# A change to a kernel

A Trainium2 kernel in Tile for eight cores. Each change is traced through the code before it is run; then its result is given, and at the end why.

## The inputs

From the reference program:

~~~python
kernel_name = 'mk_sandwich_d2_jaxref_r8_98d689'
~~~

The reference program's inputs, by name, type and shape, before any split over the cores:

~~~text
L0_attn_batch: bfloat16 [16, 512, 128]
L0_attn_W_qkv: bfloat16 [128, 384]
L0_attn_u_qkv: bfloat16 [384]
L0_attn_sigma_qkv: bfloat16 [1]
L0_attn_W_proj: bfloat16 [128, 128]
L0_attn_u_proj: bfloat16 [128]
L0_attn_sigma_proj: bfloat16 [1]
L0_ffn_W_gate: bfloat16 [128, 8]
L0_ffn_W1: bfloat16 [8, 128, 512]
L0_ffn_b1: bfloat16 [8, 512]
L0_ffn_W2: bfloat16 [8, 512, 128]
L0_ffn_b2: bfloat16 [8, 128]
L1_attn_Wq: bfloat16 [128, 128]
L1_attn_bq: bfloat16 [128]
L1_attn_Wk: bfloat16 [128, 128]
L1_attn_bk: bfloat16 [128]
L1_attn_Wv: bfloat16 [128, 128]
L1_attn_bv: bfloat16 [128]
L1_attn_Wo: bfloat16 [128, 128]
L1_attn_bo: bfloat16 [128]
L1_attn_pos_emb: bfloat16 [1, 8, 125]
L1_ffn_Win: bfloat16 [128, 64]
L1_ffn_bin_: bfloat16 [64]
L1_ffn_W1: bfloat16 [64, 16]
L1_ffn_b1: bfloat16 [64, 16]
L1_ffn_W2: bfloat16 [64, 16]
L1_ffn_b2: bfloat16 [64]
L1_ffn_Wout: bfloat16 [64, 128]
L1_ffn_bout: bfloat16 [128]
~~~

## The kernel

This version passes the check below. Parts that the changes do not touch are left out, as marked.

~~~python
import contextlib
import re
import numpy as np
import concourse.bass as bass
from concourse import mybir
A = mybir.ActivationFunctionType
O = mybir.AluOpType
X = mybir.AxisListType.X
f32, bf, f16 = mybir.dt.float32, mybir.dt.bfloat16, mybir.dt.float16
PSUM = bass.MemoryType.PSUM
RG = [list(range(8))]
EPS = 1e-5
S8 = 8.0 ** -0.5
SAFE = 80.0
def input_shard_spec():
    return {"L0_attn_batch": (("core_a", "core_b", "hbm"), None, None)}
def _consts():
    p = np.arange(128)
    c = {}
    c["ident"] = np.eye(128)
    col = np.arange(64)
    c["sel"] = ((p[:, None] // 32 == col[None] // 16) & (p[:, None] % 16 == 15 - 2 * (col[None] % 8) - col[None] // 8 % 2)).astype(float)
    c["perm"] = ((p[:, None] % 16 == p[None] // 8) & (7 - p[:, None] // 16 == p[None] % 8)).astype(float)
    c["seg"] = (np.arange(512)[None] % 16 > 0) * np.ones((128, 1))
    c["hb"] = (p[:, None] // 8 == np.arange(16)[None]).astype(float)
    q = np.arange(512)
    src = 64 * (q // 16 % 2) + 16 * (q // 128) + q % 16
    c["wsel"] = (p[:, None] == src[None]).astype(float)
    cm = np.arange(1024)
    c["mm"] = np.zeros((128, 1024))
    c["mm"][:64] = (np.arange(64)[:, None] == cm[None] // 16).astype(float)
    off, parts, o = {}, [], 0
    for k, v in c.items():
# ... lines 34 to 36 left out
    c16 = np.concatenate(parts, 1).astype(np.float16)
    m4 = (p[:, None] // 8 % 4 == np.arange(4)[None]).astype(float)
    m8 = (p[:, None] // 8 % 8 == np.arange(8)[None]).astype(float)
    ma = (p[:, None] // 32 == np.arange(4)[None]).astype(float)
    mv = (p[:, None] // 16 % 4 == np.arange(4)[None]).astype(float)
    me = (p[:, None] // 16 % 2 == np.arange(2)[None]).astype(float)
    mh = (p[:, None] // 64 == np.arange(2)[None]).astype(float)
    c32 = np.concatenate([m4, m8, ma, mv, me, mh], 1).astype(np.float32)
    return c16, off, c32
def _shape_rearrange(shape, pat, sizes):
    l, r = (re.findall(r"\([^)]*\)|\w+", s) for s in pat.split("->"))
    dims = dict(sizes)
    for n, g in zip(shape, l):
        names = g.strip("()").split()
        known = 1
        miss = None
        for a in names:
            if a in dims:
                known *= dims[a]
            else:
                miss = a
        if miss is not None:
            dims[miss] = n // known
    out = []
    for g in r:
        k = 1
        for a in g.strip("()").split():
            k *= dims[a]
        out.append(k)
    return out
BETA = {'attn0': -407.6, 'attn1': -619.6, 'attn2': 50.8, 'attn3': 187.7,
    'post0': -348.0, 'post1': -307.6, 'post2': 42.3, 'post3': 366.5, 'moe0': 37.3, 'moe1': 99.2, 'moe2': 5.0, 'moe3': 266.2, 'l10': 65.1, 'l11': -231.9, 'l12': -26.6, 'l13': 2.8, 'ffn0': -291.8, 'ffn1': 17.5, 'ffn2': -236.1, 'ffn3': 68.9, 'first': -206.6, 'prep1': 289.3, 'prep2': 141.4}
class Root:
    def __init__(self, pool, shape, dtype, name, tag=None, bufs=1, psum=False, real=None):
        self.pool, self.shape, self.dtype, self.name, self.tag, self.bufs, self.psum = pool, list(shape), dtype, name, tag, bufs, psum
        self.real = real
        self.acc = []
        self.avail = 0.0
        self.uses = 0
        self.end = 0.0
        self.alloc = real is not None
        self.fill = False
    def get(self):
        if self.real is None:
            self.real = self.pool.tile(self.shape, self.dtype, name=self.name, tag=self.tag or self.name, bufs=self.bufs)
        return self.real
    @property
    def root(self):
        return self
    def __getitem__(self, idx):
        return Lz(self, (), self.shape, None, False)[idx]
class Lz:
    def __init__(self, root, chain, shape, box, bc):
        self.root, self.chain, self.shape, self.box, self.bc = root, chain, list(shape), box, bc
    def _n(self, step, shape, box=None, bc=False):
        return Lz(self.root, self.chain + (step,), shape, box or self.box, self.bc or bc)
    def __getitem__(self, idx):
        if not isinstance(idx, tuple):
# ... lines 95 to 105 left out
    def rearrange(self, pat, **sizes):
        return self._n(("rearrange", (pat,), sizes), _shape_rearrange(self.shape, pat, sizes))
    def unsqueeze(self, a):
        s = list(self.shape)
        s.insert(a, 1)
        return self._n(("unsqueeze", (a,), {}), s)
    def to_broadcast(self, shape):
        return self._n(("to_broadcast", (shape,), {}), shape, bc=self.shape[-1] != shape[-1])
    def partition_size(self):
        return self.shape[0]
    def free_size(self):
        n = 1
        for s in self.shape[1:]:
            n *= s
        return n
    def res(self):
        x = self.root.get()
        for m, a, k in self.chain:
            x = getattr(x, m)(*a, **k)
        return x
def _res(x):
    return x.res() if isinstance(x, Lz) else x
def _over(a, b):
    return all(p < s and r < q for (p, q), (r, s) in zip(a, b))
class Gate:
    def __init__(self, root):
        self.root = Gate.Only()
        self.root.acc = [root.acc[-1]]
    class Only:
        pass
class Op:
    __slots__ = ("alts", "reads", "writes", "deps", "succ", "n", "cp", "chunk", "start", "end", "eng", "emit", "lat", "roots", "ready", "left", "undo", "t")
class Rec:
    XLAT = 0.22
    SLAT = 0.14
    def __init__(self):
        self.ops = []
        self.chunk = 0
        self.after = ()
        self.buf = None
    @contextlib.contextmanager
    def group(self):
        self.buf = []
        yield
        b, self.buf = self.buf, None
        fs = [a[1] for a, _, _ in b]
        def emit():
            for f in fs:
                f()
        ns = sum((a[3] for a, _, _ in b), ())
        self.add([("P", emit, sum(a[2] for a, _, _ in b), ns, sum(a[4] for a, _, _ in b))], [x for _, r, _ in b for x in r], [x for _, _, w in b for x in w])
    def add(self, alts, reads, writes, lat=0.0):
        o = Op()
        o.alts, o.lat, o.chunk, o.succ, o.cp = alts, lat, self.chunk, [], 0.0
        deps = {p for ap in self.after for box, p, w in ap.root.acc if w}
        for ap in reads:
            for box, p, w in ap.root.acc:
                if w and _over(box, ap.box):
                    deps.add(p)
        for ap in writes:
            for box, p, w in ap.root.acc:
                if _over(box, ap.box):
                    deps.add(p)
        o.undo = [(r, list(r.acc)) for r in {id(ap.root): ap.root for ap in list(reads) + list(writes)}.values()]
        for ap in reads:
            ap.root.acc.append((ap.box, len(self.ops), False))
        for ap in writes:
            r = ap.root
            if not (r.acc and len(alts) == 1 and alts[0][0] == "P"):
                r.acc = [t for t in r.acc if not all(a <= p and q <= b for (p, q), (a, b) in zip(t[0], ap.box))]
            r.acc.append((ap.box, len(self.ops), True))
        o.deps = deps
        o.roots = list({id(ap.root): ap.root for ap in list(reads) + list(writes)}.values())
        for r in o.roots:
            r.uses += 1
# ... lines 181 to 183 left out
    def drop(self):
        o = self.ops.pop()
        for r, acc in o.undo:
            r.acc = acc
            r.uses -= 1
        return o.alts
    def tie(self):
        first, drains = {}, {}
        for o in self.ops:
            for r in o.roots:
                if r.psum and r.tag == "ps":
                    first.setdefault(id(r), (r, o))
                    if o.alts[0][0] != "P":
                        drains.setdefault(id(r), []).extend(x for x in o.roots if x.tag and not x.psum and x is not r)
        for k, (r, o) in first.items():
            for x in drains.get(k, ()):
                if x not in o.roots:
                    o.roots.append(x)
                    x.uses += 1
    def schedule(self, beta, engs, fill=None):
# ... lines 204 to 207 left out
        for o in reversed(ops):
            c = min(a[2] for a in o.alts)
            o.cp = c + o.lat + max((ops[s].cp + (Rec.SLAT if ops[s].alts[0][0] == o.alts[0][0] else Rec.XLAT) for s in o.succ), default=0.0)
        key = {o.n: o.cp + beta.get(o.chunk, 0.0) for o in ops}
        free = {e: 0.0 for e in engs}
# ... lines 213 to 222 left out
        for o in ops:
            for r in o.roots:
                if r.tag and r.real is not None and id(r) not in pre:
                    pre.add(id(r))
                    r.alloc = True
                    slots[(id(r.pool), r.tag)].pop()
        TICK, PH, NEED = 3.4133, 2.02, 3300
        cols = {}
        def pe(t, ns):
            k = int((t + PH) / TICK)
            r = 1950.0 if cols.get(k - 1, 0) >= NEED else 1200.0
            return k, sum(max(n / r + 0.002, 0.027) for n in ns)
        rem_pe = {}
        for o in ops:
# ... lines 237 to 242 left out
        def mark(o):
            o.ready = {}
            for a in o.alts:
                e = a[0]
                t = max([r.avail for r in o.roots], default=0.0)
                for d in o.deps:
                    p = ops[d]
                    t = max(t, p.end + p.lat + ((0.0 if e == "P" else Rec.SLAT) if p.eng == e else Rec.XLAT))
                o.ready[e] = t
            o.left = -1 if any(r.tag and not r.alloc for r in o.roots) else 0
            return o
# ... lines 254 to 352 left out
def _aps(args, kw):
    out, w = [], []
    for i, a in enumerate(args):
        if isinstance(a, Lz):
            (w if i == 0 else out).append(a)
    for k, a in kw.items():
        if isinstance(a, Lz):
            (w if k in ("out", "accum_out") else out).append(a)
    return out, w
def _cost(e, m, reads, writes):
# ... lines 363 to 372 left out
    if e == "A":
        return n * 0.000833 + (0.051 if reads[0].root.psum else 0.093) + 0.093 * ptr
    if e == "G":
        return n * {"tensor_tensor": 0.00195, "memset": 0.0003, "tensor_copy": 0.0013}.get(m, 0.00093 if m == "tensor_scalar" else 0.00105) + 0.06 + 0.06 * ptr
    big = any(a.root.dtype == f32 for a in [x for x in reads if x.free_size() > 1] + writes)
    base = 0.065 + 0.067 * ptr + (0.06 if m == "scalar_tensor_tensor" and ps else 0.0)
    if m in ("tensor_reduce", "bn_stats", "max", "bn_aggr"):
        n = reads[0].free_size()
        rate = 1.0
# ... lines 382 to 398 left out
    return n / rate / 960 + base
class Eng:
    def __init__(self, rec, e, eng):
        self.rec, self.e, self.eng = rec, e, eng
    def __getattr__(self, m):
        def f(*args, **kw):
            reads, writes = _aps(args, kw)
            fn = getattr(self.eng, m)
            emit = lambda: fn(*[_res(a) for a in args], **{k: _res(a) for k, a in kw.items()})
            c = _cost(self.e, m, reads, writes)
            a = (self.e, emit, c) if self.e != "P" else (self.e, emit) + c
            if self.rec.buf is not None:
                self.rec.buf.append((a, reads, writes))
                return
            return self.rec.add([a], reads, writes)
        return f
class Pool:
    def __init__(self, pool, psum=False, eager=False, bufs=1):
        self.pool, self.psum, self.eager, self.bufs = pool, psum, eager, bufs
    def tile(self, shape, dtype, name, tag=None, bufs=None):
        if self.eager:
            if tag:
                r = Root(self.pool, shape, dtype, name, tag, 1, self.psum)
                return r
            return Root(self.pool, shape, dtype, name, None, 1, self.psum, self.pool.tile(shape, dtype, name=name))
        return Root(self.pool, shape, dtype, name, tag or name, bufs or self.bufs, self.psum)
def kernel(tc, ins, outs):
    nc = tc.nc
    rec = Rec()
    V, S, G, T = (Eng(rec, e, x) for e, x in (("V", nc.vector), ("A", nc.scalar), ("G", nc.gpsimd), ("P", nc.tensor)))
    D = nc.sync
# ... lines 430 to 436 left out
    sbp = tc.tile_pool(name="sb", bufs=1)
    sb = Pool(sbp.__enter__(), eager=True)
    wkp = tc.tile_pool(name="wk", bufs=2)
    wk = Pool(wkp.__enter__(), bufs=2)
    psp = tc.tile_pool(name="ps", bufs=1, space=PSUM)
    pp = Pool(psp.__enter__(), psum=True)
    xs = [sb.tile([128, 2, 128], bf, name=f"xs{i}") for i in range(4)]
    xin = ins["L0_attn_batch"].rearrange("b (i p) d -> i p b d", p=128)
    dma_t = [0.0]
    def ld(t, src):
        D.dma_start(out=t.res(), in_=src)
        n = 1
        for k in t.shape:
            n *= k
        dma_t[0] += max(0.36, 2 * n / 190e3)
        t.root.avail = dma_t[0] + 2.1
    ld(xs[0][:], xin[0])
    wqkv = sb.tile([128, 384], bf, name="wqkv")
    ld(wqkv[:], ins["L0_attn_W_qkv"][:, :])
    uq = sb.tile([128, 384], bf, name="uq")
    ld(uq[:], ins["L0_attn_u_qkv"][:].unsqueeze(0).to_broadcast([128, 384]))
    c16 = sb.tile([128, nid], f16, name="c16")
    ld(c16[:], c16d[:, :])
    c32 = sb.tile([128, 24], f32, name="c32")
    ld(c32[:], c32d[:, :])
    sg2 = sb.tile([128, 2], bf, name="sg2")
    ld(sg2[:, 0:1], ins["L0_attn_sigma_qkv"][:].unsqueeze(0).to_broadcast([128, 1]))
    for i in range(1, 4):
        ld(xs[i][:], xin[i])
    wp = sb.tile([128, 128], bf, name="wp")
    ld(wp[:], ins["L0_attn_W_proj"][:, :])
    up = sb.tile([128, 128], bf, name="up")
    ld(up[:], ins["L0_attn_u_proj"][:].unsqueeze(0).to_broadcast([128, 128]))
    ld(sg2[:, 1:2], ins["L0_attn_sigma_proj"][:].unsqueeze(0).to_broadcast([128, 1]))
    wg = sb.tile([128, 8], bf, name="wg")
    ld(wg[:], ins["L0_ffn_W_gate"][:, :])
    b2 = sb.tile([8, 128], bf, name="b2")
    ld(b2[:], ins["L0_ffn_b2"][:, :])
    w1 = sb.tile([128, 8, 512], bf, name="w1")
    w1l = sb.tile([128, 8, 512], bf, name="w1l", tag="big")
    w1x = sb.tile([128, 8, 512], f16, name="w1x")
    w2 = sb.tile([128, 8, 4, 128], bf, name="w2")
    ld(w1[:], ins["L0_ffn_W1"].rearrange("e d h -> d e h"))
    ld(w1l[:], ins["L0_ffn_W1"][:, 127:128, :].rearrange("e o h -> o e h").to_broadcast([128, 8, 512]))
    nc.gpsimd.dma_start(out=w1x[127:128].res(), in_=ins["L0_ffn_b1"][:, :].unsqueeze(0))
    ld(w2[:], ins["L0_ffn_W2"].rearrange("e (c h) d -> h e c d", h=128))
    w1q = sb.tile([128, 3, 128], bf, name="w1q")
    bqk = sb.tile([128, 3], bf, name="bqk")
# ... lines 485 to 487 left out
    pe = sb.tile([128, 17], bf, name="pe")
    ld(pe[:], ins["L1_attn_pos_emb"][:, :, 0:17].to_broadcast([16, 8, 17]))
    wo = sb.tile([128, 128], bf, name="wo")
    ld(wo[:], ins["L1_attn_Wo"][:, :])
    bo = sb.tile([128, 128], bf, name="bo")
    ld(bo[:], ins["L1_attn_bo"][:].unsqueeze(0).to_broadcast([128, 128]))
    win = sb.tile([128, 2, 64], bf, name="win")
    ld(win[:, 0], ins["L1_ffn_Win"][:, :])
    ld(win[:, 1], ins["L1_ffn_Win"][127:128, :].to_broadcast([128, 64]))
    fr = sb.tile([64, 2, 16], bf, name="fr")
    ld(fr[:, 0], ins["L1_ffn_b1"][:, :])
    ld(fr[:, 1], ins["L1_ffn_W1"][:, :])
    fbn = sb.tile([64, 1], bf, name="fbn")
    ld(fbn[:], ins["L1_ffn_bin_"][:].unsqueeze(1))
    b2c = sb.tile([64, 1], bf, name="b2c")
    ld(b2c[:], ins["L1_ffn_b2"][:].unsqueeze(1))
    wout = sb.tile([64, 128], bf, name="wout")
    ld(wout[:], ins["L1_ffn_Wout"][:, :])
    bout = sb.tile([128, 128], bf, name="bout")
    ld(bout[:], ins["L1_ffn_bout"][:].unsqueeze(0).to_broadcast([128, 128]))
    nc.scalar.preload_act_table_set("natural_log_exp_and_others")
    cc16 = lambda k: c16[:, off[k][0] : off[k][1]]
    ident, sel, perm, seg, hb, wsel = (cc16(k) for k in ("ident", "sel", "perm", "seg", "hb", "wsel"))
    m4, m8, ma, mv4, me2, mh2 = c32[:, 0:4], c32[:, 4:12], c32[:, 12:16], c32[:, 16:20], c32[:, 20:22], c32[:, 22:24]
    nb = sb.tile([128, 16], f32, name="nb")
    for n in range(16):
        G.memset(nb[:, n : n + 1], -float(n))
    epst = sb.tile([128, 1], f32, name="epst")
    V.memset(epst[:], EPS)
    zero = sb.tile([128, 512], bf, name="zero")
    V.memset(zero[:], 0.0)
    one = sb.tile([1, 128], f16, name="one")
    V.memset(one[:], 1.0)
    o16 = sb.tile([16, 128], f16, name="o16")
    V.memset(o16[:], 1.0)
    gsm = sb.tile([128, 2], f32, name="gsm")
    xo1s = [sb.tile([128, 256], f16, name=f"xo1{i}") for i in range(2)]
    for t in xo1s:
        G.memset(t[:], 1.0)
    def wt(name, dt=f32, n=512):
        return pp.tile([128, n], dt, name=name, tag="ps", bufs=4)
    def acc(name, shape, tag):
        return pp.tile(shape, f32, name=name, tag="acc", bufs=2)
    def sct(name, shape, tag="sc"):
        return pp.tile(shape, f32, name=name, tag="ps", bufs=4)
    def mmx(out, l, r, start=True, stop=True, **k):
        T.matmul(out, l, r, start=start, stop=stop, skip_group_check=True, **k)
    def both(*fs):
        alts = []
        for f in fs[:-1]:
            f()
            alts += rec.drop()
        fs[-1]()
        rec.ops[-1].alts = alts + rec.ops[-1].alts
    def scaled(o, x, m, engs="VGA"):
        f = {
            "V": lambda: V.tensor_scalar(o, x, m, 1.0, O.mult, O.mult),
            "G": lambda: G.tensor_scalar(o, x, m, 1.0, O.mult, O.mult),
            "A": lambda: S.mul(o, x, m),
        }
        both(*[f[e] for e in engs])
    def relu(o, ps):
        both(lambda: S.activation(o, ps, A.Relu), lambda: V.tensor_scalar(o, ps, 0.0, None, O.max))
    def copy(o, ps):
        both(lambda: S.copy(o, ps), lambda: V.tensor_copy(o, ps))
    def after(*aps):
        rec.after = aps
    def zstart(ps_ap, *aps):
        after(*aps)
        mmx(ps_ap, zero[:, 0:128], zero[:, 0 : ps_ap.free_size()], stop=False)
        after()
    def rstd(var_ap, tag):
        l = wk.tile([128, 2], f32, name="lnv", tag="lnv" + tag)
        S.activation(l[:], var_ap, A.Ln, bias=epst[:])
        r = wk.tile([128, 2], f32, name="rst", tag="rst" + tag)
        S.activation(r[:], l[:], A.Exp, scale=-0.5)
        return r
    def ln_stats(srcs, tag):
        st = wk.tile([128, 2, 6], f32, name="st", tag="st" + tag)
        mv = wk.tile([128, 2, 2], f32, name="mv", tag="mv" + tag)
        for i in range(2):
            V.bn_stats(st[:, i], srcs[i])
            V.bn_aggr(mv[:, i], st[:, i])
        return mv, rstd(mv[:, :, 1], tag)
    def ln_apply(dst, srcs, tag):
        mv, r = ln_stats(srcs, tag)
        nm = wk.tile([128, 2], f32, name="nm", tag="nm" + tag)
        V.scalar_tensor_tensor(nm[:], mv[:, :, 0], -1.0, r[:], O.mult, O.mult)
        for i in range(2):
            both(
                lambda: S.activation(dst[:, i], srcs[i], A.Identity, bias=nm[:, i : i + 1], scale=r[:, i : i + 1]),
                lambda: V.tensor_scalar(dst[:, i], srcs[i], r[:, i : i + 1], nm[:, i : i + 1], O.mult, O.add),
            )
    def ln_residual(dst, ys, xsrc, tag, centered=True):
        mv, r = ln_stats(ys, tag)
        if not centered:
            nm = wk.tile([128, 2], f32, name="nm", tag="nm" + tag)
            V.scalar_tensor_tensor(nm[:], mv[:, :, 0], -1.0, r[:], O.mult, O.mult)
        for i in range(2):
            x = xsrc[i]
            if not centered:
                xm = wk.tile([128, 128], f32, name="xm", tag="xm" + tag, bufs=2)
                both(
                lambda: G.tensor_scalar(xm[:], x, nm[:, i : i + 1], None, O.add),
                lambda: S.activation(xm[:], x, A.Identity, bias=nm[:, i : i + 1]),
                lambda: V.tensor_scalar(xm[:], x, nm[:, i : i + 1], None, O.add),
            )
                x = xm[:]
            V.scalar_tensor_tensor(dst[:, i], ys[i], r[:, i : i + 1], x, O.mult, O.add)
    def center(dst, src, n=128):
        mu = wk.tile([128, 1], f32, name="mu", tag="mu")
        p = src.partition_size()
        V.tensor_reduce(mu[0:p], src, X, O.add)
        V.tensor_scalar(mu[0:p], mu[0:p], -1.0 / 128, None, O.mult)
        V.tensor_scalar(dst, src, mu[0:p], None, O.add)
    def transp(src, tag):
        pt = wt("pt", f16, 256)
        with rec.group():
            for j in range(2):
                T.transpose(pt[:, 128 * j : 128 * j + 128], src[:, j], ident)
        return pt
    k4s = sb.tile([128, 4], f32, name="k4s")
    def pre_a(i):
        xn = wk.tile([128, 2, 128], f16, name="xn")
        ln_apply(xn, [xs[i][:, b] for b in range(2)], "a")
        pt = transp(xn, "a")
        xnT = wk.tile([128, 256], f16, name="xnT")
        copy(xnT[:], pt[:])
        return xnT
    qTs, k4t, vat = [], [], []
    scx = sb.tile([128, 1], f32, name="scx")
    sqs = sb.tile([128, 2, 4, 256], bf, name="sqs", tag="sq")
    unsafe = sb.tile([128, 1], mybir.dt.int32, name="unsafe")
    osx = sb.tile([128, 4, 2, 16, 8], f16, name="osx", tag="ox")
    tri = sb.tile([128, 896], bf, name="tri", tag="tri")
    qTa = sb.tile([128, 4, 2, 128], f16, name="qT")
    k4a = sb.tile([128, 4, 4, 256], f16, name="k4")
    vaa = sb.tile([128, 4, 2, 16, 9], f16, name="va")
    def guard():
        G.memset(osx[:], 0.0)
        G.memset(tri[:], 0.0)
        G.affine_select(tri[:], tri[:], [[-1, 896]], O.is_ge, -1e30, base=384, channel_multiplier=1)
        pn = wt("pn")
        with rec.group():
# ... lines 632 to 634 left out
        ET = mybir.EngineType
        nmx = sb.tile([128, 2, 16], f32, name="nmx")
        V.tensor_reduce(nmx[:], pn[:, 0:256].rearrange("p (k g h) -> p k h g", k=2, h=16), X, O.max)
        nmc = sb.tile([128, 2, 16], f16, name="nmc")
        V.tensor_scalar(nmc[:], nmx[:], 60000.0, None, O.min)
# ... lines 640 to 643 left out
        nh = sb.tile([16, 2], f32, name="nh")
        V.tensor_reduce(nh[:], pn2[0:16, :].rearrange("p (k c) -> p k c", k=2), X, O.max)
        bd = sb.tile([16, 1], f32, name="bd")
        V.tensor_scalar(bd[:], nh[:, 0:1], nh[:, 1:2], scx[0:16], O.mult, O.mult)
        fl = sb.tile([16, 1], f16, name="fl")
# ... lines 649 to 652 left out
        pa, pb = (pp.tile([128, 512], f32, name=n, tag="ac", bufs=2) for n in ("gpa", "gpb"))
        rec.chunk = "guard"
        def again():
# ... lines 656 to 662 left out
            with tc.If(flag > 0), tc.tile_critical(sync_engine=ET.DVE):
                sem = tc.alloc_semaphore("again")
                PE, DV, AC = nc.tensor, nc.vector, nc.scalar
                with nc.Fori(0, 4, engines=engs) as i, nc.Fori(0, 2, engines=engs) as b, nc.Fori(0, 4, engines=engs) as m:
                    base = i * (8 * 66) + b * (4 * 66) + m * 66
                    cnt = [0]
                    def step(eng, fs):
                        eng.wait_ge(sem, base + cnt[0])
                        for f in fs:
                            f().then_inc(sem, 1)
                        cnt[0] += len(fs)
# ... lines 674 to 678 left out
                    for g in range(4):
                        rs = slice(32 * g, 32 * g + 32)
                        step(PE, [mm(ps, qs[rs], ks[rs], True, True)])
                        step(DV, [lambda: DV.tensor_tensor(ps, ps, TR[:, bass.ds(i * -128 + 384, 512)], O.add)])
                        step(DV, [lambda: DV.tensor_reduce(n_[:, 0:1], ps, X, O.max)])
                        step(DV, [lambda: DV.tensor_scalar(n_[:, 0:1], n_[:, 0:1], -1.0, None, O.mult)])
                        step(AC, [lambda: AC.activation(E, ps, A.Exp, bias=n_[:, 0:1])])
# ... lines 686 to 690 left out
                    assert cnt[0] == 66, cnt
        rec.add([("X", again, 0.6)], [unsafe[:], tri[:]] + [qTa[:], k4a[:], vaa[:]] + [gsm[:]], [sqs[:], osx[:], pa[:], pb[:]])
    def pre_b(i, xnT):
        pq = wt("pq")
        mmx(pq[:, 0:256], wqkv[:, 0:128], xnT[:])
        mmx(pq[:, 256:512], wqkv[:, 128:256], xnT[:])
        copy(qTa[:, i].rearrange("p a b -> p (a b)"), pq[:, 0:256])
        kT = wk.tile([128, 256], f16, name="kT")
        copy(kT[:], pq[:, 256:512])
        pv = wt("pv")
        with rec.group():
            for b in range(2):
                mmx(pv[:, 128 * b : 128 * b + 128], xnT[:, 128 * b : 128 * b + 128], wqkv[:, 256:384])
        G.memset(vaa[:, i, :, :, 8:9], 1.0)
        copy(vaa[:, i, :, :, 0:8], pv[:, 0:256].rearrange("p (b h d) -> p b h d", b=2, h=16))
        for m in range(4):
            scaled(k4a[:, m, i], kT[:], k4s[:, m : m + 1])
        for k, t in enumerate((qTa[:, i].rearrange("p a b -> p (a b)"), kT[:])):
            o = sqs[:, k, i]
            both(lambda: S.activation(o, t, A.Square), lambda: G.tensor_tensor(o, t, t, O.mult), lambda: V.tensor_tensor(o, t, t, O.mult))
    def attn(i):
        opt = acc("ops", [128, 512], "ao")
# ... lines 713 to 716 left out
        for b in range(2):
            for kb in range(i, -1, -1):
                for half in range(2):
                    P = wk.tile([128, 8, 128], f16, name="P", bufs=5)
# ... lines 721 to 730 left out
                    if kb == i:
                        G.affine_select(P[:], P[:], [[0, 8], [1, 128]], O.is_ge, 0.0, base=0, channel_multiplier=-1)
                    with rec.group():
                        for h in range(8):
                            mmx(ops[:, b, 8 * half + h], P[:, h], vaa[:, kb, b, 8 * half + h], start=False, stop=(kb == 0))
                    yield
        osb = wk.tile([128, 2, 16, 8], f16, name="osb")
        rin = wk.tile([128, 2, 16], f32, name="rin")
        V.reciprocal(rin[:], ops[:, :, :, 8])
        V.tensor_tensor(osb[:], ops[:, :, :, 0:8], rin[:].unsqueeze(3).to_broadcast([128, 2, 16, 8]), O.mult)
        osbg[i] = Gate(osb)
        V.copy_predicated(osb[:].rearrange("p b h d -> p (b h d)"), unsafe[:].to_broadcast([128, 256]), osx[:, i].rearrange("p b h d -> p (b h d)"))
        osbs[i] = osb
        yield
    wps = sb.tile([128, 128], f16, name="wps")
    x1s, osbs, osbg, wxs, x2rs, x3s = {}, {}, {}, {}, {}, {}
    def post(i):
# ... lines 748 to 752 left out
        oT = wk.tile([128, 256], f16, name="oT")
        copy(oT[:], pt[:])
        py = wt("py")
        with rec.group():
            for j in range(2):
                mmx(py[:, 128 * j : 128 * j + 128], oT[:, 128 * j : 128 * j + 128], wps[:])
        x1 = sb.tile([128, 2, 128], f32, name=f"x1{i}")
        ln_residual(x1, [py[:, 128 * j : 128 * j + 128] for j in range(2)], [xs[i][:, j] for j in range(2)], "b")
        x1s[i] = x1
        yield
        xn = wk.tile([128, 2, 128], f16, name="xn1")
        ln_apply(xn, [x1[:, j] for j in range(2)], "c")
        pt = transp(xn, "c")
        xnT = wk.tile([128, 256], f16, name="xn1T")
        copy(xnT[:], pt[:])
        xo1 = xo1s[i % 2]
        copy(xo1[0:127], pt[0:127])
        yield
        pg = wt("pg")
        with rec.group():
            for j in range(2):
                mmx(pg[:, 8 * j : 8 * j + 8], xnT[:, 128 * j : 128 * j + 128], wg[:])
        g = wk.tile([128, 2, 8], f32, name="g")
        V.tensor_copy(g[:].rearrange("p a b -> p (a b)"), pg[:, 0:16])
        top = wk.tile([128, 2, 8], f32, name="top")
        for j in range(2):
            V.max(top[:, j], g[:, j])
        msk = wk.tile([128, 2, 8], f32, name="msk")
        V.tensor_tensor(msk[:], g[:], top[:, :, 1:2].to_broadcast([128, 2, 8]), O.is_ge)
        V.tensor_tensor(g[:], g[:], top[:, :, 0:1].to_broadcast([128, 2, 8]), O.subtract)
        e = wk.tile([128, 2, 8], f32, name="e")
        S.activation(e[:], g[:], A.Exp)
        V.tensor_tensor(e[:], e[:], msk[:], O.mult)
        sm = wk.tile([128, 2], f32, name="sm")
        V.tensor_reduce(sm[:], e[:], X, O.add)
        V.reciprocal(sm[:], sm[:])
        w = wk.tile([128, 2, 8], f32, name="w")
        V.scalar_tensor_tensor(w[:], e[:], 0.125, sm[:].unsqueeze(2).to_broadcast([128, 2, 8]), O.mult, O.mult)
        w16 = wk.tile([128, 2, 8], f16, name="w16")
        V.tensor_copy(w16[:], w[:])
        yield
        pw = wt("pw", f16, 256)
        with rec.group():
            for j in range(2):
                T.transpose(pw[0:8, 128 * j : 128 * j + 128], w16[:, j], ident)
        wT = wk.tile([8, 256], f16, name="wT")
        copy(wT[:], pw[0:8, :])
        xwT = wk.tile([128, 8, 256], f16, name="xwT")
        for e2 in range(4):
            pr = wt("prp", f16)
            with rec.group():
                for k in range(2):
                    for j in range(2):
                        T.transpose(pr[:, 256 * k + 128 * j : 256 * k + 128 * j + 128], w16[:, j, 2 * e2 + k : 2 * e2 + k + 1].to_broadcast([128, 128]), ident)
            V.tensor_tensor(
                xwT[:, 2 * e2 : 2 * e2 + 2], pr[:].rearrange("p (k c) -> p k c", k=2), xo1[:].unsqueeze(1).to_broadcast([128, 2, 256]), O.mult
            )
            yield
        wxs[i] = wT, xwT
    def moe(i):
        wT, xwT = wxs[i]
# ... lines 814 to 816 left out
        py = pyt[:, 0:2]
        for j in range(2):
            mmx(py[:, j], wT[:, 128 * j : 128 * j + 128], b2[:], start=False, stop=False)
        for e in range(8):
            hT = wk.tile([128, 4, 256], bf, name="hT", bufs=4)
# ... lines 822 to 834 left out
        x2s = wk.tile([128, 2, 128], bf, name="x2s")
        ln_residual(x2s, [py[:, j] for j in range(2)], [x1s[i][:, j] for j in range(2)], "d", centered=False)
        x2r = sb.tile([128, 2, 128], bf, name=f"x2r{i}")
        def send():
            a, b = x2s[:].res(), x2r[:].res()
            with tc.collective(replica_groups=RG, shared_outs=[b], sems=1) as cc:
                (recv,) = cc.sems
                cc.remote_dma_broadcast_einops(
                    b.rearrange("p j d -> p (j d)"), a.rearrange("p j d -> p (j d)"), remote_sem=recv, rearrange="R (q S) f -> S (R q) f", sizes={"S": 8, "q": 16}
                )
                cc.wait_inc(recv, 16, acquire=[b])
        rec.add([("C", send, 0.5)], [x2s[:]], [x2r[:]], lat=6.0)
        x2rs[i] = x2r
        yield
    def l1(i):
        x2r = x2rs[i]
        xn = wk.tile([128, 2, 128], f16, name="xn3")
# ... lines 852 to 856 left out
        xT = wk.tile([128, 16, 16], f16, name="xn3T")
        xv = xT[:].rearrange("d s (R b) -> d b s R", b=2)
        for b in range(2):
            copy(xv[:, 1 - b], pt[:, 128 * b : 128 * b + 128].rearrange("d (s R) -> d s R", R=8))
        yield
        xR = wk.tile([128, 16, 2, 16], f16, name="xn3R")
        for hh in range(2):
            both(lambda: G.tensor_copy(xR[:, :, hh], xT[:]), lambda: S.copy(xR[:, :, hh], xT[:]), lambda: V.tensor_copy(xR[:, :, hh], xT[:]))
        rhs = xT[:].rearrange("d s b -> d (s b)")
        pq = sct("pq1", [128, 512], "mh" if i == 2 else "sc")
        mmx(pq[:, 0:256], w1q[:, 0], rhs)
        mmx(pq[:, 256:512], w1q[:, 1], rhs)
        qT = wk.tile([128, 16, 16], f16, name="qT1")
        kh = wk.tile([128, 16, 2, 16], f16, name="kT1")
        both(
            lambda: S.activation(qT[:].rearrange("d s b -> d (s b)"), pq[:, 0:256], A.Identity, bias=bqf[:, 0:1]),
            lambda: V.tensor_scalar(qT[:].rearrange("d s b -> d (s b)"), pq[:, 0:256], bqf[:, 0:1], None, O.add),
        )
        for hh in range(2):
            kv = pq[:, 256:512].rearrange("d (s b) -> d s b", b=16)
            both(
                lambda: S.activation(kh[:, :, hh], kv, A.Identity, bias=bqf[:, 1 + hh : 2 + hh], scale=s8m[:, hh : hh + 1]),
                lambda: V.tensor_scalar(kh[:, :, hh], kv, s8m[:, hh : hh + 1], bqf[:, 1 + hh : 2 + hh], O.mult, O.add),
            )
        qm = wk.tile([128, 16, 8, 16], f16, name="qm")
# ... lines 882 to 884 left out
        ac = pp.tile([128, 16, 2, 16], f32, name="ac", tag="ac", bufs=2)
# ... lines 886 to 888 left out
        for s4 in range(2):
            with rec.group():
                for s in range(8 * s4, 8 * s4 + 8):
                    l = qm[:, s].rearrange("p h b -> p (h b)")
                    mmx(ac[:, s].rearrange("p h t -> p (h t)"), l, kh[:, s].rearrange("p h t -> p (h t)"), start=False)
        for s4 in range(2):
            with rec.group():
                for s in range(8 * s4, 8 * s4 + 8):
                    l = qm[:, s].rearrange("p h b -> p (h b)")
                    mmx(kn[:, 32 * s : 32 * s + 32], l, pec[:].rearrange("p h n -> p (h n)"))
        e0 = wk.tile([128, 512], f16, name="e0")
        V.tensor_scalar(e0[:], acf, -40.0, None, O.max)
        ev = wk.tile([128, 512], f32, name="ev")
        S.activation(ev[:], e0[:], A.Exp, scale=-1.0)
        S.activation(ev[:], ev[:], A.Ln, bias=1.0)
        gt = wk.tile([128, 512], f16, name="gt")
        S.activation(gt[:], ev[:], A.Exp, scale=-1.0)
        pos = wk.tile([128, 16, 32], f16, name="pos")
        psn = wk.tile([128, 512], f16, name="psn")
        V.tensor_tensor_scan(psn[:], seg, gt[:], 0.0, O.mult, O.add)
        pv_, ps_ = pos[:].rearrange("p t a -> p a t"), psn[:].rearrange("p (a t) -> p a t", t=16)
        both(lambda: S.copy(pv_, ps_), lambda: V.tensor_copy(pv_, ps_))
        cf = wk.tile([128, 16, 32], f16, name="cf")
        copy(cf[:].rearrange("p n a -> p a n"), kn[:].rearrange("p (a n) -> p a n", n=16))
        for s4 in range(2):
            with rec.group():
                for s in range(8 * s4, 8 * s4 + 8):
                    mmx(ac[:, s].rearrange("p h t -> p (h t)"), qm[:, s].rearrange("p h b -> p (h b)"), pe0[:].rearrange("p h t -> p (h t)"), start=False)
        yield
        pv = sct("pv1", [128, 512], "mh" if i == 2 else "sc")
        wv = w1q[:, 2].rearrange("c (h p e) -> c p h e", h=2, p=4)
        with rec.group():
            for g in range(4):
                mmx(pv[:, 128 * g : 128 * g + 128], xR[:, 4 * g : 4 * g + 4].rearrange("d s h b -> d (s h b)"), wv)
        pvs = wk.tile([128, 16, 2, 16], f16, name="pvs")
        copy(pvs[:].rearrange("p k h e -> p (k h e)"), pv[:])
        vb = wk.tile([128, 16, 2, 2, 16], f16, name="vb")
        for al in range(2):
            for hh in range(2):
                scaled(vb[:, :, al, hh], pvs[:, :, hh], mv4[:, 2 * al + hh : 2 * al + hh + 1])
        yield
        act = ac[:].rearrange("p s h t -> p t (s h)")
        prs = []
        for n in range(16):
            m = 16 - n
            if n > 2:
                after(prs[n - 3])
            pr = wk.tile([128, 16, 32], f16, name="pr", bufs=8)
            prs.append(pr)
            rl = pos
            if n:
                rl = wk.tile([128, 16, 32], f16, name="rl", bufs=6)
                both(
                    lambda: S.activation(rl[:, n:16], pos[:, n:16], A.Relu, bias=nb[:, n : n + 1]),
                    lambda: V.tensor_scalar(rl[:, n:16], pos[:, n:16], float(n), 0.0, O.subtract, O.max),
                )
                after()
            cb = cf[:, n : n + 1].to_broadcast([128, m, 32])
            both(lambda: G.tensor_tensor(pr[:, n:16], rl[:, n:16], cb, O.mult), lambda: V.tensor_tensor(pr[:, n:16], rl[:, n:16], cb, O.mult))
            mmx(act[:, n:16], ident, pr[:, n:16], start=False, stop=(n == 15))
            yield
        mx = wk.tile([128, 32], f32, name="mx")
        V.tensor_reduce(mx[:], ac[:].rearrange("p s h t -> p (s h) t"), X, O.max)
        nmx = wk.tile([128, 32], f16, name="nmx")
        V.tensor_scalar(nmx[:], mx[:], -1.0, None, O.mult)
        mmx(acf.rearrange("p (a t) -> p a t", t=16), ident, nmx[:].unsqueeze(2).to_broadcast([128, 32, 16]), start=False)
        ex = wk.tile([128, 32, 16], f16, name="ex")
        S.activation(ex[:].rearrange("p a t -> p (a t)"), acf, A.Exp)
        yield
        sm = wt("sm1")
        with rec.group():
            for t in range(16):
                mmx(sm[:, 0:32], ident, ex[:, :, t], start=(t == 0), stop=(t == 15))
        ri = wk.tile([128, 32], f32, name="ri")
        V.reciprocal(ri[:], sm[:, 0:32])
        em = wk.tile([128, 32, 2, 8], f16, name="em")
        for e in range(2):
            scaled(em[:, :, e], ri[:].unsqueeze(2).to_broadcast([128, 32, 8]), me2[:, e : e + 1])
        pt = wt("pat", f16, 512)
        exf = ex[:].rearrange("p a t -> p (a t)")
# ... lines 969 to 971 left out
        at = wk.tile([128, 4, 128], f16, name="at")
        copy(at[:].rearrange("p g c -> p (g c)"), pt[:])
        pms = [sct("pm", [128, 512], "mh" if i == 2 else "sc") for _ in range(2)]
        with rec.group():
# ... lines 976 to 985 left out
        ms = wk.tile([128, 2, 4, 64], f16, name="ms")
# ... lines 987 to 995 left out
        oe = wk.tile([128, 8, 8, 4, 4], f16, name="oe")
        for a in range(4):
            scaled(oe[:, :, :, :, a].rearrange("p k R g -> p (k R) g"), po[:, 0:256].rearrange("p (g k) -> p k g", g=4), ma[:, a : a + 1], "VA")
        py = acc("pyo", [128, 2, 128], "am" if i == 2 else "ao")
# ... lines 1000 to 1007 left out
        x3 = wk.tile([128, 2, 128], f32, name="x3")
# ... lines 1009 to 1012 left out
    def ffn(i):
        x3 = x3s[i]
        xn = wk.tile([128, 2, 128], f16, name="xn4")
# ... lines 1016 to 1018 left out
        xT = wk.tile([128, 256], f16, name="xn4T")
        copy(xT[:], pt[:])
        yield
        py = acc("pyf", [128, 2, 128], "")
# ... lines 1023 to 1025 left out
        hf = wk.tile([128, 8, 256], f16, name="hf")
# ... lines 1027 to 1038 left out
        xo = wk.tile([128, 2, 128], bf, name="xo")
        ln_residual(xo, [py[:, j] for j in range(2)], [x3[:, j] for j in range(2)], "h")
        ga = sb.tile([128, 2, 8, 128], bf, name=f"ga{i}", tag={1: "tri", 2: "ox", 3: "sq"}.get(i))
        def send():
            a, b = xo[:].res(), ga[:].res()
            with tc.collective(replica_groups=RG, shared_outs=[b], sems=1) as cc:
                (recv,) = cc.sems
                cc.remote_dma_broadcast_einops(b, a, remote_sem=recv, repeat="R p b f -> S p b R f")
                cc.wait_inc(recv, 16, acquire=[b])
            for k in range(2):
                D.dma_start(out=out[i, k], in_=b[:, k])
        rec.add([("C", send, 0.5)], [xo[:]], [ga[:]], lat=12.0)
    scr = sb.tile([128, 384], f32, name="scr")
    tq = sb.tile([128, 2], f32, name="tq")
    tqb = sb.tile([128, 2], bf, name="tqb")
    ssq = sb.tile([128, 2], f32, name="ssq")
    rho = sb.tile([128, 2], f32, name="rho")
    sgf = sb.tile([128, 2], f32, name="sgf")
    def spectral(k, w, u, n):
        V.tensor_tensor(scr[:, 0:n], w[:], u[:], O.mult)
        V.tensor_reduce(tq[:, k : k + 1], scr[:, 0:n], X, O.add)
        V.tensor_copy(tqb[:, k : k + 1], tq[:, k : k + 1])
        ps = wt("sp")
        lt = tqb[:, k : k + 1].to_broadcast([128, 128])
        mmx(ps[:, 0:n], lt, w[:])
        mmx(ps[:, n : n + 1], lt, tqb[:, k : k + 1])
        S.activation(scr[:, 0:n], ps[:, 0:n], A.Square, accum_out=ssq[:, k : k + 1])
        V.reciprocal(rho[:, k : k + 1], ssq[:, k : k + 1])
        V.tensor_tensor(rho[:, k : k + 1], rho[:, k : k + 1], ps[:, n : n + 1], O.mult)
        V.tensor_copy(sgf[:, k : k + 1], sg2[:, k : k + 1])
    def first():
        xT = pre_a(0)
        spectral(0, wqkv, uq, 384)
# ... lines 1072 to 1081 left out
    def prep1():
        spectral(1, wp, up, 128)
        lr = sb.tile([128, 2], f32, name="lr")
# ... lines 1085 to 1087 left out
        wpc = sb.tile([128, 128], f32, name="wpc")
# ... lines 1089 to 1091 left out
        for e in range(8):
            both(lambda: G.tensor_tensor(w1x[0:127, e], w1[0:127, e], w1l[0:127, e], O.subtract), lambda: V.tensor_tensor(w1x[0:127, e], w1[0:127, e], w1l[0:127, e], O.subtract))
            yield
    def prep2():
        nonlocal win1, w2o, obr, bor, wop, pec, pe0, bqf, s8m
        late = sb.tile([128, 3, 1024], bf, name="late", tag="big")
        w1b = late[:, 0].rearrange("p (a b) -> p a b", b=16)
        w2b = late[0:64, 1].rearrange("p (a b) -> p a b", b=16)
        mmk = late[0:64, 2].rearrange("p (a b) -> p a b", b=16)
        ldl = lambda t, src: rec.add([("D", lambda: D.dma_start(out=t.res(), in_=src), 1.0)], [], [t], lat=10.0)
        ldl(w1b, ins["L1_ffn_W1"][:, :].unsqueeze(0).to_broadcast([128, 64, 16]))
        ldl(w2b, ins["L1_ffn_W2"][:, :].unsqueeze(0).to_broadcast([64, 64, 16]))
        ldl(late[0:64, 2], c17d[0:64, :])
        wln = sb.tile([128, 64], f32, name="wln")
        V.tensor_tensor(wln[:], win[:, 0], win[:, 1], O.subtract)
        win1 = sb.tile([128, 8, 128], f16, name="win1")
        w1v = win1[:].rearrange("p k (m h) -> p (k m) h", h=16)
        G.tensor_tensor(w1v, wln[:].unsqueeze(2).to_broadcast([128, 64, 16]), w1b, O.mult)
        frs = sb.tile([64, 16], f16, name="frs")
        fb32 = sb.tile([64, 1], f32, name="fb32")
        V.tensor_copy(fb32[:], fbn[:])
        V.scalar_tensor_tensor(frs[:], fr[:, 1], fb32[:], fr[:, 0], O.mult, O.add)
        wrow = win1[127:128].rearrange("o k (m h) -> o (k m) h", h=16)
        rec.add([("D", lambda: D.dma_start(out=wrow.res(), in_=frs[:].res()), 0.4)], [frs[:]], [wrow], lat=6.0)
        yield
        wex = sb.tile([64, 64, 16], bf, name="wex")
        G.tensor_tensor(wex[:], w2b, mmk, O.mult)
        yield
        woc = sb.tile([64, 128], bf, name="woc")
        center(woc[:], wout[:])
        w2o = sb.tile([128, 8, 128], f16, name="w2o")
# ... lines 1123 to 1129 left out
        boc = sb.tile([128, 2, 128], f32, name="boc")
        center(boc[:, 0], bout[:])
        center(boc[:, 1], bo[:])
        wocn = sb.tile([128, 128], bf, name="wocn")
        center(wocn[:], wo[:])
        obr = sb.tile([1, 2, 128], f16, name="obr")
        bor = sb.tile([1, 2, 128], f16, name="bor")
# ... lines 1137 to 1143 left out
        wop = sb.tile([128, 4, 128], bf, name="wop")
# ... lines 1145 to 1149 left out
        pec = sb.tile([128, 2, 16], f16, name="pec")
        pe32 = sb.tile([128, 17], f32, name="pe32")
        V.tensor_copy(pe32[:], pe[:])
        dif = sb.tile([128, 16], f32, name="dif")
        V.tensor_tensor(dif[:], pe32[:, 1:17], pe32[:, 0:16], O.subtract)
        dd = sb.tile([128, 16], f32, name="dd")
        V.tensor_copy(dd[:, 0:1], dif[:, 0:1])
        V.tensor_tensor(dd[:, 1:16], dif[:, 1:16], dif[:, 0:15], O.subtract)
        pe0 = sb.tile([128, 2, 16], f16, name="pe0")
        bqf = sb.tile([128, 3], f32, name="bqf")
        V.tensor_copy(bqf[:, 0:1], bqk[:, 0:1])
        s8m = sb.tile([128, 2], f32, name="s8m")
# ... lines 1162 to 1168 left out
    def run(g, chunk):
        rec.chunk = chunk
        for _ in g:
            rec.chunk = chunk
# ... lines 1173 to 1183 left out
    def junk(r):
        t = r.get()
        t = t[:, 3] if len(r.shape) == 3 else t[:, 384:512]
        z = zero[:, 0:128].res()
        nc.tensor.matmul(t, z, z, start=False, stop=False, skip_group_check=True)
# ... lines 1189 to 1192 left out
    ET = mybir.EngineType
# ... lines 1194 to 1202 left out
~~~

## The check

Each version is built for the chip and then run in the instruction-level simulator with its race detector on. The run must end, and the outputs must be finite and agree with the reference within bounds. A version can fail by a data race, a semaphore race, a deadlock, NaN or inf, wrong values, a read of memory that it has not written, or a refusal by the build. The simulator fills memory that was never written with NaN and refuses most reads of bytes that still belong to an earlier tile. Tile gives a tile its slot at its first write; tiles of one tag take their slots in the order in which the code first writes them, while other ready work may be reordered; a deadlock over slots is found when the kernel is built.

## Change 1, to the kernel above

~~~diff
--- before.py
+++ after.py
@@ -64,8 +64,8 @@
             k *= dims[a]
         out.append(k)
     return out
-BETA = {'attn0': -407.6, 'attn1': -619.6, 'attn2': 50.8, 'attn3': 187.7,
-    'post0': -348.0, 'post1': -307.6, 'post2': 42.3, 'post3': 366.5, 'moe0': 37.3, 'moe1': 99.2, 'moe2': 5.0, 'moe3': 266.2, 'l10': 65.1, 'l11': -231.9, 'l12': -26.6, 'l13': 2.8, 'ffn0': -291.8, 'ffn1': 17.5, 'ffn2': -236.1, 'ffn3': 68.9, 'first': -206.6, 'prep1': 289.3, 'prep2': 141.4}
+BETA = {'attn0': -12.9, 'attn1': -21.0, 'attn2': 47.9, 'attn3': 43.5,
+    'post0': 21.4, 'post1': 54.7, 'post2': 39.3, 'post3': 184.1, 'moe0': 12.8, 'moe1': -38.4, 'moe2': -56.2, 'moe3': 92.5, 'l10': -55.9, 'l11': -147.3, 'l12': -157.8, 'l13': -105.1, 'ffn0': -160.2, 'ffn1': -54.9, 'ffn2': -68.6, 'ffn3': 71.1, 'first': -10.4, 'prep1': -8.4, 'prep2': 34.3}
 class Root:
     def __init__(self, pool, shape, dtype, name, tag=None, bufs=1, psum=False, real=None):
         self.pool, self.shape, self.dtype, self.name, self.tag, self.bufs, self.psum = pool, list(shape), dtype, name, tag, bufs, psum
@@ -550,6 +550,10 @@
         both(lambda: S.activation(o, ps, A.Relu), lambda: V.tensor_scalar(o, ps, 0.0, None, O.max))
     def copy(o, ps):
         both(lambda: S.copy(o, ps), lambda: V.tensor_copy(o, ps))
+    class VG:
+        def __getattr__(self, m):
+            return lambda *a, **k: both(lambda: getattr(G, m)(*a, **k), lambda: getattr(V, m)(*a, **k))
+    VG = VG()
     def after(*aps):
         rec.after = aps
     def zstart(ps_ap, *aps):
@@ -574,7 +578,9 @@
         nm = wk.tile([128, 2], f32, name="nm", tag="nm" + tag)
         V.scalar_tensor_tensor(nm[:], mv[:, :, 0], -1.0, r[:], O.mult, O.mult)
         for i in range(2):
+            gs = [] if srcs[i].root.psum else [lambda: G.tensor_scalar(dst[:, i], srcs[i], r[:, i : i + 1], nm[:, i : i + 1], O.mult, O.add)]
             both(
+                *gs,
                 lambda: S.activation(dst[:, i], srcs[i], A.Identity, bias=nm[:, i : i + 1], scale=r[:, i : i + 1]),
                 lambda: V.tensor_scalar(dst[:, i], srcs[i], r[:, i : i + 1], nm[:, i : i + 1], O.mult, O.add),
             )
@@ -778,18 +784,18 @@
         for j in range(2):
             V.max(top[:, j], g[:, j])
         msk = wk.tile([128, 2, 8], f32, name="msk")
-        V.tensor_tensor(msk[:], g[:], top[:, :, 1:2].to_broadcast([128, 2, 8]), O.is_ge)
-        V.tensor_tensor(g[:], g[:], top[:, :, 0:1].to_broadcast([128, 2, 8]), O.subtract)
+        VG.tensor_tensor(msk[:], g[:], top[:, :, 1:2].to_broadcast([128, 2, 8]), O.is_ge)
+        VG.tensor_tensor(g[:], g[:], top[:, :, 0:1].to_broadcast([128, 2, 8]), O.subtract)
         e = wk.tile([128, 2, 8], f32, name="e")
         S.activation(e[:], g[:], A.Exp)
-        V.tensor_tensor(e[:], e[:], msk[:], O.mult)
+        VG.tensor_tensor(e[:], e[:], msk[:], O.mult)
         sm = wk.tile([128, 2], f32, name="sm")
         V.tensor_reduce(sm[:], e[:], X, O.add)
         V.reciprocal(sm[:], sm[:])
         w = wk.tile([128, 2, 8], f32, name="w")
         V.scalar_tensor_tensor(w[:], e[:], 0.125, sm[:].unsqueeze(2).to_broadcast([128, 2, 8]), O.mult, O.mult)
         w16 = wk.tile([128, 2, 8], f16, name="w16")
-        V.tensor_copy(w16[:], w[:])
+        VG.tensor_copy(w16[:], w[:])
         yield
         pw = wt("pw", f16, 256)
         with rec.group():
@@ -907,7 +913,7 @@
         psn = wk.tile([128, 512], f16, name="psn")
         V.tensor_tensor_scan(psn[:], seg, gt[:], 0.0, O.mult, O.add)
         pv_, ps_ = pos[:].rearrange("p t a -> p a t"), psn[:].rearrange("p (a t) -> p a t", t=16)
-        both(lambda: S.copy(pv_, ps_), lambda: V.tensor_copy(pv_, ps_))
+        both(lambda: G.tensor_copy(pv_, ps_), lambda: S.copy(pv_, ps_), lambda: V.tensor_copy(pv_, ps_))
         cf = wk.tile([128, 16, 32], f16, name="cf")
         copy(cf[:].rearrange("p n a -> p a n"), kn[:].rearrange("p (a n) -> p a n", n=16))
         for s4 in range(2):
@@ -939,6 +945,7 @@
             if n:
                 rl = wk.tile([128, 16, 32], f16, name="rl", bufs=6)
                 both(
+                    lambda: G.tensor_scalar(rl[:, n:16], pos[:, n:16], float(n), 0.0, O.subtract, O.max),
                     lambda: S.activation(rl[:, n:16], pos[:, n:16], A.Relu, bias=nb[:, n : n + 1]),
                     lambda: V.tensor_scalar(rl[:, n:16], pos[:, n:16], float(n), 0.0, O.subtract, O.max),
                 )
~~~

### Trace

1. Hunks in order.
 - `BETA`: new priority offsets for 23 chunks; it feeds `key = {o.n: o.cp + beta.get(o.chunk, 0.0) for o in ops}`. No buffer or index is named.
 - `class VG` / `VG = VG()`: a two-engine recorder, G then V, through `both`.
 - `ln_apply`: an optional GpSimd `tensor_scalar` into `dst[:, i]` from `srcs[i]`, `r`, `nm`.
 - `post`: four ops on `msk`, `g`, `e`, `w16` may go to GpSimd.
 - `l1`: the `pos` from `psn` copy may go to GpSimd.
 - `l1` loop: `rl[:, n:16]` may be produced by GpSimd.
 No tag, buffer count, shape, PSUM bank or semaphore is altered.

2. BETA. The keys before and after are the same 23 names, so no chunk loses its entry; "guard" has none in either and takes 0.0. Does a priority alter correctness? Dependencies come from `add`, through `_over` on boxes and `rec.after`, and not from beta. Tagged roots are held back by `o.left = -1 if any(r.tag and not r.alloc for r in o.roots) else 0`. Lines 254 to 352 of `schedule`, which hand out the slots, are left out, so the exact order cannot be formed.

3. Can the new order make a later tile of a one-slot tag be written too soon? `w1l` and `late` share "big"; `tri`/`ga1`, `osx`/`ga2` and `sqs`/`ga3` share their tags with one slot each. `Root.uses` counts every op on a root, and a root without a slot marks its op with `o.left = -1`. For `w1l`, `ld` calls `t.res()` before scheduling, so `real` is set, and `slots[(id(r.pool), r.tag)].pop()` takes the single slot. `late` therefore starts without one. Underneath, Tile orders the reuse of bytes by its own releases. A bad order could only show as a build-time slot cycle, and no printed line shows one.

4. `VG` scoping. The class statement binds local `VG`, and `VG = VG()` evaluates the right side first, giving an instance. `__getattr__` closes over `both`, `G`, `V`, all bound in `kernel` before `post` runs. `VG.tensor_tensor(msk[:], ...)` calls `both(f0, f1)`: f0 records through `G`, `rec.drop()` pops it, f1 records through `V`, and `rec.ops[-1].alts = alts + rec.ops[-1].alts`. One op remains with two alternatives.

5. Does `drop` leave a trace for in-place ops? Take `VG.tensor_tensor(g[:], g[:], top..., O.subtract)`. `o.undo` copies `r.acc` per distinct root before the appends; `drop` puts it back and does `r.uses -= 1` once per root, matching the `r.uses += 1` loop over distinct roots. The second recording sees the original list, and deps hold the earlier `msk` read of `g` (a WAR) and the `g` copy from PSUM. Lines 181 to 183 are left out, but the passing three-way `scaled` uses the same mechanism, with two drops per op.

6. GpSimd operands in `post`. Is any in PSUM? `pg` is read by `V.tensor_copy(g..., pg[:, 0:16])`, which stays V. `g`, `top`, `msk`, `e`, `w`, `w16` come from `wk`, a pool opened without `space=PSUM`, so they are SBUF. The Trainium skill's PSUM page forbids GpSimd there, and none is touched. The `is_ge` form in a GpSimd `tensor_tensor` is new; the kernel uses mult and subtract there. The Trainium skill does not list a comparison as excluded, and its engine page describes elementwise `tensor_tensor` with ordinary fp32 compute. The acceptance of that operation is a residual doubt.

7. Values: `msk` is 1.0 where `g >= top[:, :, 1]`, an exact fp32 comparison; the subtraction and product are fp32; `w16` is a cast from f32 to f16. Each matches the V form up to rounding.

8. `ln_apply`. Is `srcs[i].root.psum` available? In `pre_a`, `xs[i][:, b]` is an `Lz` whose root came from `Pool(..., eager=True)`, psum False; in `post`, `x1[:, j]` likewise. If a caller passes PSUM, `gs` is empty. `xn` in `wk` is SBUF f16. The scalars `r[:, i:i+1]` and `nm[:, i:i+1]` are both f32 `[128, 1]`, so a shared dtype holds. Late binding of `i`: `both` runs each lambda at once, and `emit` keeps the evaluated arguments. For i=0 and i=1 the operation is x*r + nm, as on V.

9. Ordering of a GpSimd `xn` write: `nm` and `r` come from V and S. `reads` includes both, so `add` records deps; Tile adds the cross-engine waits. Cross-core hazard in the eight Q7 cores: each new op reads partition p and writes partition p, so a core only follows itself. That removes the skill's stale-read case for consecutive Pool instructions; other consumers wait on completion.

10. `x2r` filled by a collective: the l1 LN source lines 852 to 856 are left out. If `ln_apply` takes `x2r`, `nm` comes after `bn_stats` has read it on V, and `cc.wait_inc(recv, 16, acquire=[b])` lists the buffer for Tile. A GpSimd read behind it is tracked as any read.

11. `pos` copy: `pv_` is `p a t` viewed over `pos[128,16,32]`, with extents 32 by 16; `ps_` splits 512 as 32 by 16. Shapes match, both f16 SBUF. Free-dimension strides only; the partition stays dim 0.

12. `rl`. n=1: `rl[:, 1:16]` = max(pos-1, 0), 15x32 elements. n=8: 8x32. n=15: one row. n=0 skips, `rl = pos`. The consumer reads `rl[:, n:16]`, exactly what was written, so no unwritten byte is read. ScalarE gives Relu(pos-n), the same value. Both scalars are immediates.

13. Does `after` still bind? For n=3, `after(prs[0])` precedes the `both`; each recording computes `deps` from `rec.after`, and the last stays; `after()` follows. `rl` with 6 slots and `pr` with 8 keep their counts, and GpSimd may now make both `rl` and `pr`, in the order rl then pr on its queue. No cycle: `pr[n]` needs `rl[n]`, which needs `pr[n-3]`.

14. Costs for `m` in "G" exist: `tensor_tensor`, `tensor_copy`, `tensor_scalar`. A G read of PSUM never arises, so no cost gap is met.

15. PE fill: `junk` adds zeros with `start=False` into whichever root the left-out lines choose; its choice may shift with BETA, but no printed line makes it hit live data with clear bits.

16. Weighing: no certain fault was found. Possible faults, in order, are a slot cycle from the new BETA and a refusal of `is_ge` on GpSimd. The riskiest new access is the GpSimd write of `rl[:, n:16]`, closed by the identical `rl[:, n:16]` read and the recorded dependence. The forecast is that the version passes.

Verdict before the run: it passes the check (chance of passing: 80 in 100).

### Result

The version was refused by the build.

~~~text
AssertionError: tensor_tensor on nc.gpsimd: is_ge with in0 dt.float32, in1 dt.float32 and out dt.float32 has no Pool-engine datapath: with a floating-point out the Pool engine runs only pow, or add, subtract and mult on floating-point inputs (neuron-cc: NCC_IBIR766 "the Pool engine only supports pow/add/subtract/mult for float TensorTensor", or NCC_IXCG966 / NCC_IXCG083 when in0 is a 32- or 64-bit integer); use nc.vector.tensor_tensor
~~~

## Trying a fix

Step 6 left the acceptance of `is_ge` as a doubt; the message settles it. On the Pool engine a `tensor_tensor` with a floating-point output runs only pow, add, subtract and mult. The change turned the `msk` line into `VG.tensor_tensor(..., O.is_ge)`, and `VG` records a GpSimd alternative, which the schedule took. The three dt.float32 operands are `g`, the broadcast `top` slice and `msk`, all declared `f32`. As a `tensor_tensor`, the comparison must therefore have VectorE as its only engine, as the message advises. Barring `is_ge` inside `VG` would do as well, but this is its one comparison. The other two `VG.tensor_tensor` lines use subtract and mult, and the new Pool forms elsewhere are `tensor_scalar` and `tensor_copy`, so they stay.

~~~diff
--- before.py
+++ after.py
@@ -785,5 +785,5 @@
             V.max(top[:, j], g[:, j])
         msk = wk.tile([128, 2, 8], f32, name="msk")
-        VG.tensor_tensor(msk[:], g[:], top[:, :, 1:2].to_broadcast([128, 2, 8]), O.is_ge)
+        V.tensor_tensor(msk[:], g[:], top[:, :, 1:2].to_broadcast([128, 2, 8]), O.is_ge)
         VG.tensor_tensor(g[:], g[:], top[:, :, 0:1].to_broadcast([128, 2, 8]), O.subtract)
         e = wk.tile([128, 2, 8], f32, name="e")
~~~

With one VectorE alternative, the comparison can no longer reach the Pool engine, and its reads, write and dependencies stay the same. No tile, tag or buffer count changes. The build stopped at this line, so it may have hidden a refusal of `G.tensor_scalar` with subtract and max in `l1`, or a slot cycle from the new `BETA` order. Neither is shown by a printed line, so a pass is the likelier outcome. Chance of passing: 80 in 100.

The patched version passed the check.

The run confirms that the message's line was the fault and that no second one hid behind it; the patched version was not run on a chip. The patch cures the fault for the check. It gives up the GpSimd alternative for `msk` alone and adds no order. The run does not show which alternatives the schedule took, so the other new GpSimd forms, such as `rl` with `O.max`, are not proven singly. No printed line needs the same mend.

## Why change 1 failed

The deciding rule comes from the message: with a floating-point output, the Pool engine's `tensor_tensor` has no comparison among its operations. Before the change the `msk` line was recorded through `V` alone, so the schedule had no GpSimd alternative to choose, and the Vector engine takes the comparison. Which of the `post` chunks was first given to GpSimd is not shown.

On a chip. The build refuses this version, so no program exists and nothing reaches a chip.

The trace in hindsight. Step 6 went wrong. It reached the right operation and asked the right question, but took the lack of a stated exclusion as a sign of permission and left only "a residual doubt". Step 7 then gave the value of that comparison as on V, though the Pool engine has no datapath for it. Step 16 kept "a refusal of `is_ge` on GpSimd" only as a possible fault, ranked it below a slot cycle, and forecast a pass.

The printed code gave a hint, though no proof. Every printed `G.tensor_tensor` of the kernel before the change uses `O.mult` or `O.subtract`; the printed `O.is_ge` calls on G are `affine_select`, another instruction. The old `msk` line was the only printed `tensor_tensor` with a comparison, and it ran on V. Among the printed lines, `is_ge` was thus the one operation that the change newly gave to GpSimd's `tensor_tensor`.

The `rl` of step 12 may be made on G by a `tensor_scalar`, which the message's rule for `tensor_tensor` does not cover; that alternative stays in the patched version. The slot cycle of step 16 is absent there too: the patched version keeps the new `BETA` and was built.

To carry over. When a change gives a `tensor_tensor` to GpSimd, even as one alternative of several, check its operation against the Pool engine's list for a floating-point output: pow, or add, subtract and mult on floating-point inputs. With such an output a comparison such as `is_ge` is refused by the build.
